# A change to a kernel

A Trainium2 kernel in raw Bass for eight cores. Each change is traced through the code before it is run; then its result is given, and at the end why.

## The inputs

From the reference program:

~~~python
kernel_name = 'mk_cond_resid_d1_seqx_r2_7c2c72'
_drawn_inputs = setup_inputs
def setup_inputs(seed: int=0):
    np.random.seed(seed)
    _w = jnp.asarray
    def _rec_inputs():
        import jax
        import jax.numpy as jnp
        _rk = jax.random.key(seed)
        x = 7.22e-05 + 1 * jax.random.normal(jax.random.fold_in(_rk, 1), (32, 512, 512), jnp.float32)
        _lenS = 512 - jax.random.randint(jax.random.fold_in(_rk, 7), (32,), 0, max(1, 512 // 4) + 1, jnp.int32)
        _lenS2 = 512 - jax.random.randint(jax.random.fold_in(_rk, 8), (32,), 0, max(1, 512 // 4) + 1, jnp.int32)
        cond_512 = 0.0061147 + 1.02565 * jax.random.normal(jax.random.fold_in(_rk, 11), (32, 256), jnp.float32)
        return (x, cond_512)
    x, cond_512 = _rec_inputs()
    def _L0_cond_setup():
        import jax, jax.numpy as jnp
        import numpy as np
        import math
        HEAD_NUM = 16
        EPS = 1e-08
        def modulated_linear(x, s, aff_w, aff_b, w, b):
            style = s @ aff_w.T + aff_b
            w_mod = w[None, :, :] * style[:, None, :]
            demod = jax.lax.rsqrt(jnp.sum(w_mod * w_mod, axis=2) + EPS)
            w_mod = w_mod * demod[:, :, None]
            return jnp.einsum('bni,boi->bno', x, w_mod) + b
        key = jax.random.key(seed)
        ks = jax.random.split(key, 6)
        B, N, F, S = (8, 512, 512, 256)
        return {'x': jax.random.normal(ks[0], (B, N, F), dtype=jnp.float32), 's': jax.random.normal(ks[1], (B, S), dtype=jnp.float32), 'k_aff_w': jax.random.normal(ks[2], (F, S), dtype=jnp.float32) * 0.02, 'k_aff_b': jnp.ones((F,), dtype=jnp.float32), 'k_w': jax.random.normal(ks[3], (F, F), dtype=jnp.float32) * 0.02, 'k_b': jnp.zeros((F,), dtype=jnp.float32), 'o_aff_w': jax.random.normal(ks[4], (F, S), dtype=jnp.float32) * 0.02, 'o_aff_b': jnp.ones((F,), dtype=jnp.float32), 'o_w': jax.random.normal(ks[5], (F, F), dtype=jnp.float32) * 0.02, 'o_b': jnp.zeros((F,), dtype=jnp.float32)}
    _L0_cond_all = _L0_cond_setup()
    _L0_cond_in = {k: v for k, v in _L0_cond_all.items() if k in ('k_aff_w', 'k_aff_b', 'k_w', 'k_b', 'o_aff_w', 'o_aff_b', 'o_w', 'o_b')}
    del _L0_cond_all
    return {'x': x, 'cond_512': cond_512, 'L0_cond_k_aff_w': _L0_cond_in['k_aff_w'], 'L0_cond_k_aff_b': _L0_cond_in['k_aff_b'], 'L0_cond_k_w': _L0_cond_in['k_w'], 'L0_cond_k_b': _L0_cond_in['k_b'], 'L0_cond_o_aff_w': _L0_cond_in['o_aff_w'], 'L0_cond_o_aff_b': _L0_cond_in['o_aff_b'], 'L0_cond_o_w': _L0_cond_in['o_w'], 'L0_cond_o_b': _L0_cond_in['o_b']}
def setup_inputs(seed=0):
    import zlib
    import numpy as np
    out = dict(_drawn_inputs(seed))
    spreads = {'L0_cond_k_aff_b': (1.0, 0.2),
     'L0_cond_k_b': (0.0, 0.1),
     'L0_cond_o_aff_b': (1.0, 0.2),
     'L0_cond_o_b': (0.0, 0.1)}
    factors = {}
    for name, (base, spread) in spreads.items():
        noise = np.random.default_rng([zlib.crc32(name.encode()), seed]).standard_normal(out[name].shape)
        drawn = base * np.exp(spread * noise) if base else spread * noise
        out[name] = jnp.asarray(drawn.astype(out[name].dtype))
    for name, factor in factors.items():
        out[name] = (out[name] * factor).astype(out[name].dtype)
    return out
~~~

## The kernel

This version passes the check below. Parts that the changes do not touch are left out, as marked.

~~~python
from contextlib import ExitStack
import concourse.bass as bass
from concourse import mybir
from concourse.alu_op_type import AluOpType as ALU
F32 = mybir.dt.float32
F32R = mybir.dt.float32r
ACT = mybir.ActivationFunctionType
AX_X = mybir.AxisListType.X
P = 128
CORES = 8
B = 32 // CORES
N, F, S = 512, 512, 256
H, D = 16, 32
C = F // P
SC = S // P
HC = H // C
G = N // P
Q = 4
QT = P // Q
PAIRS = QT // 2
OCT = QT // 8
BLK = 2 * H
NQ = B * Q
SCALE = float(D) ** -0.5
EPS = 1e-8
DMA = 16
AFF_BK, AFF_BO, BIAS_O = (C * n for n in range(3))
BIAS_K = 3 * C
COND = BIAS_K + H
PAIR_MASK = COND + SC * 32
PART = PAIR_MASK + 2
IDENT = PART + B
CONSTS = IDENT + P
HALF = P // 2
ITEMS = [("k", b, c, None) for b in range(B) for c in range(C)]
ITEMS += [("o", b, c, None) for b in range(B - 1) for c in range(C)]
ITEMS += [("o", B - 1, c, half) for half in range(2) for c in range(C)]
FIRST_O = B * C
LAST_O = FIRST_O + (B - 1) * C
ROUNDS = NQ // 2
FILLS = [[5, 6, 7], [8, 9], [10, 11], [12, 13], [14, 15, 16], [17, 18, 19], [20, 21, 22], [23, 24, 25]]
AFTER = FILLS[-1][-1] + 1
SPLITS = {3: 0, 5: 1}
def in_other_bank(p):
    return 2 <= p < C or p >= AFTER and (p - AFTER) % 4 >= 2
def in_front(p):
    return max((o for o in range(p) if (in_other_bank(o), o % 2) == (in_other_bank(p), p % 2)), default=None)
def place_of(c, hh):
    return C * hh + c
def build(nc, x, consts_in, turn_in, k_aff_t, k_w_t, o_aff_t, o_w_t, out):
# ... lines 51 to 53 left out
    with ExitStack() as ctx:
        def sb(name, shape, dtype=F32):
            return ctx.enter_context(nc.sbuf_tensor(name, shape, dtype))
        consts = sb("consts", [P, CONSTS])
# ... lines 58 to 65 left out
        demod_k = sb("demod_k", [P, H, B])
# ... lines 67 to 69 left out
        small = sb("small", [P, 1])
        xs = sb("xs", [P, B, C, N])
        split = sb("split", [P, 2, 2, C, N], F32R)
        kt = sb("kt", [P, 2, P, H])
        kd = sb("kd", [P, G, 2 * PAIRS, BLK])
        vs = sb("vs", [P, Q * OCT, P])
        ex = sb("ex", [P, 2, 512])
# ... lines 77 to 90 left out
        oc_last = oc[:, :, :, :].rearrange("p g c t -> p (g c t)").rearrange("p (s g c t) -> p s g c t", s=2, g=G, c=C)
        ident = consts[:, IDENT:IDENT + P]
        cond = consts[:, COND:COND + SC * 32].rearrange("p (k b) -> p k b", k=SC)
        part = consts[:, PART:PART + B]
        pair_mask = consts[:, PAIR_MASK:PAIR_MASK + 2]
        names = """
            consts_loaded turn_loaded aff_o_loaded wo_loaded zeroed
            style_k_ps style_o_ps var_k_ps turned_k_ps var_o_ps wk_squared wo_squared wo_hi wo_lo
            padded parts_ps parts_out factors_k factors_o root_k root_o split_hi split_lo proj_ps
            wk_act wk_pool half_ps kt_act kt_dve kd_dve kd_act kd_landed s_ps v_ps
            max_ready shifted exp_ready sum_ready inv_ready inv_masked
            prob_ready turned pt_act pt_dve pt_pool vs_ready av_ps ot_ready x_biased o_out stored""".split()
        s = {name: ctx.enter_context(nc.semaphore(name)) for name in names}
        def sems(name, count):
            return [ctx.enter_context(nc.semaphore(f"{name}{n}")) for n in range(count)]
        aff_k_loaded = sems("aff_k_loaded", 2)
        wk_loaded = sems("wk_loaded", C)
        x0_loaded = sems("x0_loaded", C)
        x_loaded = sems("x_loaded", B)
        oc_landed = sems("oc_landed", B + 1)
        oc_pool = sems("oc_pool", B + 1)
        def bank_pair(name):
            return ctx.enter_context(nc.psum_tensor(name, [P, 2, 512], F32))
        ps_p = bank_pair("ps_p")
        ps_s = bank_pair("ps_s")
        ps_v = bank_pair("ps_v")
        ps_a = bank_pair("ps_a")
        REGROUP = [(hh, g) for g in range(G) for hh in range(HC)]
        OF_POOL = [hg for n, hg in enumerate(REGROUP) if n in (3, 6, 9, 11, 13, 15)]
        OF_SP = [hg for hg in REGROUP if hg not in OF_POOL]
        def by_group(tile):
            return tile.rearrange("p (g t) -> p g t", g=G)
        def half_of(tile, half):
            return by_group(tile)[:, :, HALF * half:HALF * half + HALF]
        def kd_dma(eng, r, g):
            rows, slot, k = slice(32 * g, 32 * g + 32), 2 * r // Q % 2, 2 * r % Q
            return eng.dma_start(kd[rows, g, :, :].rearrange("p n f -> p (n f)"),
                                 kt[rows, slot, QT * k:QT * k + 2 * QT, :].rearrange("p t h -> p (t h)"))
        def oc_dma(eng, b, hh, g):
            return eng.dma_start(oc[32 * hh:32 * hh + 32, g, :, :], ot[32 * g:32 * g + 32, b % 2, HC * hh:HC * hh + HC, :])
        def oc_last_dma(eng, half, hh, g):
            return eng.dma_start(oc_last[32 * hh:32 * hh + 32, half, g, :, :],
                                 ot_last[32 * g:32 * g + 32, half, HC * hh:HC * hh + HC, :])
        def operand(b, i, half):
            return oc[:, :, i, :] if half is None else oc_last[:, half, :, i, :]
        def bank_of(p):
            return (ps_a if in_other_bank(p) else ps_p)[:, p % 2, :]
        def late_bank(p):
            return (ps_v if p < 2 else ps_s)[:, p % 2, :]
        block = ctx.enter_context(nc.Block())
        @block.sync
        def _(sp):
            def load():
                affine = k_aff_t.rearrange("(k p) i -> p k i", p=P)
                sp.dma_start(aff_k[:, :, 0:F // 2], affine[:, :, 0:F // 2]).then_inc(aff_k_loaded[0], DMA)
                sp.dma_start(consts[:, :], consts_in).then_inc(s["consts_loaded"], DMA)
                for c in range(2):
                    sp.dma_start(wk[:, c, :], wk_v[c]).then_inc(wk_loaded[c], DMA)
                    sp.dma_start(xs[:, 0, c, :], x_v[0, c]).then_inc(x0_loaded[c], DMA)
                sp.dma_start(aff_k[:, :, F // 2:F], affine[:, :, F // 2:F]).then_inc(aff_k_loaded[1], DMA)
                for c in range(2, C):
                    sp.dma_start(wk[:, c, :], wk_v[c]).then_inc(wk_loaded[c], DMA)
                for c in range(2, C):
                    sp.dma_start(xs[:, 0, c, :], x_v[0, c]).then_inc(x0_loaded[c], DMA)
                sp.dma_start(to_group[:, :, :], turn_in).then_inc(s["turn_loaded"], DMA)
                sp.wait_ge(s["half_ps"], 2)
                sp.dma_start(xs[:, 1, :, :], x_v[1].rearrange("c p n -> p c n")).then_inc(x_loaded[1], DMA)
                sp.wait_ge(s["proj_ps"], 1)
                sp.dma_start(wo_t[:, :, :], o_w_t.rearrange("(c p) o -> p c o", p=P)).then_inc(s["wo_loaded"], DMA)
                sp.dma_start(aff_o[:, :, :], o_aff_t.rearrange("(k p) i -> p k i", p=P)).then_inc(s["aff_o_loaded"], DMA)
            def load_x(b):
                sp.dma_start(xs[:, b, :, :], x_v[b].rearrange("c p n -> p c n")).then_inc(x_loaded[b], DMA)
            def diagonal(r):
                sp.wait_ge(s["kt_act"], C * (2 * r // Q) + C)
                if r == 1:
                    sp.wait_ge(s["kt_dve"], C)
                sp.wait_ge(s["s_ps"], 2 * r)
                for g in range(G):
                    kd_dma(sp, r, g).then_inc(s["kd_landed"], DMA)
            def regroup_out(b):
                sp.wait_ge(s["ot_ready"], Q * b + Q)
                if b == 0:
                    sp.wait_ge(s["wo_lo"], C)
                    sp.wait_ge(s["wo_squared"], C)
                else:
                    sp.wait_ge(s["split_lo"], C * b)
                for hh, g in OF_SP:
                    oc_dma(sp, b, hh, g).then_inc(oc_landed[b], DMA)
            def regroup_last(half):
                sp.wait_ge(s["ot_ready"], NQ - 2 + 2 * half)
                if half == 0:
                    sp.wait_ge(s["split_lo"], C * (B - 1))
                for hh, g in OF_SP:
                    oc_last_dma(sp, half, hh, g).then_inc(oc_landed[B - 1 + half], DMA)
            def store(b, c):
                done = C * b + c + 1 if b < B - 1 else C * B + c + 1
                sp.wait_ge(s["o_out"], done)
                sp.dma_start(out_v[b, c], xs[:, b, c, :]).then_inc(s["stored"], DMA)
            load()
            sp.wait_ge(s["s_ps"], 1)
            load_x(2)
            diagonal(1)
# ... lines 193 to 208 left out
            store(1, C - 1)
            regroup_last(1)
            for b in range(2, B):
                for c in range(C):
                    store(b, c)
            sp.wait_ge(s["stored"], B * C * DMA)
        @block.tensor
        def _(pe):
            def warm_up(bank, count):
                pe.wait_ge(s["padded"], 1)
                zeros = ex[:, 0, 0:2 * P]
                for _ in range(count):
                    nc.tensor.matmul(bank[:, 0:2 * P], zeros[:, 0:P], zeros, start=True, stop=True)
            def style_k(bank, half):
                if half == 0:
                    pe.wait_ge(s["consts_loaded"], DMA)
                pe.wait_ge(aff_k_loaded[half], DMA)
                for c in range(2 * half, 2 * half + 2):
                    for k in range(SC):
                        last = nc.tensor.matmul(bank[:, B * c:B * c + B], aff_k[:, k, P * c:P * c + P],
                                                cond[:, k, 0:B], start=(k == 0), stop=(k == SC - 1))
                last.then_inc(s["style_k_ps"], 1)
            def style_o(bank):
                pe.wait_ge(s["aff_o_loaded"], DMA)
                for c in range(C):
                    for k in range(SC):
                        last = nc.tensor.matmul(bank[:, B * c:B * c + B], aff_o[:, k, P * c:P * c + P],
                                                cond[:, k, 0:B], start=(k == 0), stop=(k == SC - 1))
                last.then_inc(s["style_o_ps"], 1)
            def partial_rows(bank, chunks, columns, rows):
                for k in range(chunks):
                    last = nc.tensor.matmul(bank[32 * k:32 * k + 32, :], columns[:, k, :], rows[:, k, :],
                                            start=True, stop=True)
                last.then_inc(s["parts_ps"], 1)
            def sum_parts(n, chunks, rows, bank, done):
                pe.wait_ge(s["parts_out"], n)
                used = slice(0, 32 * chunks)
                for c in range(C):
                    last = nc.tensor.matmul(bank[:, B * c:B * c + B], rows[used, P * c:P * c + P], part[used, :],
                                            start=True, stop=True)
                last.then_inc(s[done], 1)
            def turn_variance(bank):
                pe.wait_ge(s["turn_loaded"], DMA)
                pe.wait_ge(s["factors_k"], 5)
                for hh in range(HC):
                    last = nc.tensor.matmul(bank[:, C * B * hh:C * B * hh + C * B], to_group[:, hh, :],
                                            var_k[:, :, :].rearrange("p c b -> p (c b)"), start=True, stop=True)
                last.then_inc(s["turned_k_ps"], 1)
            def bank_free(p):
                o = in_front(p)
                if p in (AFTER + 2, AFTER + 3):
                    pe.wait_ge(s["ot_ready"], NQ - 2 + p % 2 + 1)
                elif o < FIRST_O:
                    pe.wait_ge(s["kt_act"], o + 1)
                else:
                    pe.wait_ge(s["o_out"], o - FIRST_O + 1)
            def keys(p):
                _, b, c, _ = ITEMS[p]
                bank = bank_of(p)
                bank_free(p)
                if c == 0:
                    pe.wait_ge(s["wk_pool"], C * b)
                    pe.wait_ge(x_loaded[b], DMA)
                for hh in range(HC):
                    for i in range(C):
                        for g in range(G):
                            last = nc.tensor.matmul(bank[32 * g:32 * g + 32, P * hh:P * hh + P],
                                                    wk_of[:, b % 2, i, P * c + D * hh:P * c + D * hh + D],
                                                    xs[:, b, i, P * g:P * g + P], start=(i == 0), stop=(i == C - 1))
                last.then_inc(s["proj_ps"], 1)
            def first_keys(p, half):
                bank = bank_of(p) if half == 0 else late_bank(p)
                for hh in range(HC):
                    for i in range(2 * half, 2 * half + 2):
                        if p == 0 and hh == 0:
                            pe.wait_ge(s["wk_act"], i + 1)
                            pe.wait_ge(x0_loaded[i], DMA)
                        for g in range(G):
                            last = nc.tensor.matmul(bank[32 * g:32 * g + 32, P * hh:P * hh + P],
                                                    wk_of[:, 0, i, P * p + D * hh:P * p + D * hh + D],
                                                    xs[:, 0, i, P * g:P * g + P], start=(i % 2 == 0), stop=(i % 2 == 1))
                last.then_inc(s["half_ps" if half == 0 else "proj_ps"], 1)
            def outputs(p):
                _, b, c, half = ITEMS[p]
                bank = bank_of(p)
                if half is not None:
                    bank = bank[:, 0:G * HALF]
                operands = C * b + (C if half else 0)
                bank_free(p)
                for i in range(C):
                    if c == 0:
                        pe.wait_ge(s["split_lo"], operands + i + 1)
                        if b == 0:
                            pe.wait_ge(s["wo_lo"], i + 1)
                    for a, d in ((0, 0), (0, 1), (1, 0)):
                        moving = split[:, b % 2, d, i, :]
                        if half is not None:
                            moving = half_of(moving, half)
                        last = nc.tensor.matmul(bank, wo[:, a, i, P * c:P * c + P], moving,
                                                start=(i == 0 and a == d), stop=(i == C - 1 and a == 1))
                last.then_inc(s["proj_ps"], 1)
            def projection(p):
                if p < FIRST_O:
                    keys(p)
                else:
                    outputs(p)
            def scores(q):
                b, k = divmod(q, Q)
                if q < 2:
                    pe.wait_ge(s[("kd_dve", "kd_act")[q]], 1)
                else:
                    pe.wait_ge(s["kd_landed"], q // 2 * G * DMA)
                if q >= 2:
                    pe.wait_ge(s["shifted"], q - 1)
                for u in range(OCT):
                    for pair in range(4):
                        tok = QT * k + 8 * u + 2 * pair
                        last = nc.tensor.matmul(
                            ps_s[32 * pair:32 * pair + 32, q % 2, P * u:P * u + P],
                            kt[:, b % 2, tok:tok + 2, :].rearrange("p t h -> p (t h)"),
                            kd[:, :, PAIRS * (q % 2) + 4 * u + pair, :], start=True, stop=True)
                last.then_inc(s["s_ps"], 1)
            def values(q):
                b, k = divmod(q, Q)
                if q >= 2:
                    pe.wait_ge(s["vs_ready"], q - 1)
                for u in range(OCT):
                    tok = QT * k + 8 * u
                    last = nc.tensor.transpose(ps_v[:, q % 2, P * u:P * u + P],
                                               kt[:, b % 2, tok:tok + 8, :].rearrange("p t h -> p (t h)"), ident)
                last.then_inc(s["v_ps"], 1)
            def attention(q):
                k = q % Q
# ... lines 342 to 348 left out
                    pe.wait_ge(s["factors_o"], 3)
                for u in range(OCT):
                    for g in range(G):
                        last = nc.tensor.matmul(ps_a[32 * g:32 * g + 32, q % 2, P * u:P * u + P],
                                                vs[:, OCT * k + u, 32 * g:32 * g + 32], pt[:, q % 2, g, u, :],
                                                start=True, stop=True)
                last.then_inc(s["av_ps"], 1)
            warm_up(ps_s[:, 1, :], 7)
            style_k(ps_v[:, 0, :], 0)
            warm_up(ps_s[:, 1, :], 16)
            first_keys(0, 0)
            style_k(ps_v[:, 0, :], 1)
            first_keys(1, 0)
            pe.wait_ge(s["factors_k"], 4)
            pe.wait_ge(s["wk_squared"], C)
            partial_rows(ps_v[:, 1, :], C, style_sq[:, 0, :, :], wk_sq)
            first_keys(2, 0)
            sum_parts(1, C, ex[:, 0, :], ps_s[:, 0, :], "var_k_ps")
            first_keys(3, 0)
            turn_variance(ps_s[:, 1, :])
            first_keys(0, 1)
            first_keys(1, 1)
            first_keys(2, 1)
            pe.wait_ge(s["factors_k"], 9)
            first_keys(3, 1)
            keys(C)
            for r in range(ROUNDS):
                scores(2 * r)
                scores(2 * r + 1)
                values(2 * r)
                values(2 * r + 1)
                if r == 0:
                    style_o(ps_a[:, 0, :])
                    projection(FILLS[0][0])
# ... lines 383 to 399 left out
        def _(act):
            def wo_high(i):
                nc.scalar.activation(wo[:, 0, i, :], wo_t[:, i, :], ACT.Copy).then_inc(s["wo_hi"], 1)
            def scale_wk(i):
                act.wait_ge(wk_loaded[i], DMA)
                act.wait_ge(s["factors_k"], 1 + i // 2 * 2)
                nc.scalar.activation(wk_of[:, 0, i, :], wk[:, i, :], ACT.Copy,
                                     scale=style[:, 0, i, 0:1]).then_inc(s["wk_act"], 1)
            def split_high(b, i, half=None):
                dst = split[:, b % 2, 0, i, :]
                dst = by_group(dst) if half is None else half_of(dst, half)
                nc.scalar.activation(dst, operand(b, i, half), ACT.Copy,
                                     scale=style[:, 1, i, b:b + 1]).then_inc(s["split_hi"], 1)
            def slot_free(b):
                if b >= 2:
                    act.wait_ge(s["proj_ps"], FIRST_O + C * (b - 1))
            def split_out(b, i):
                if i == 0:
                    slot_free(b)
                    act.wait_ge(oc_landed[b], len(OF_SP) * DMA)
                    act.wait_ge(oc_pool[b], len(OF_POOL) * DMA)
                split_high(b, i)
            def split_last_out(half):
                b = B - 1
                if half == 0:
                    slot_free(b)
                act.wait_ge(oc_landed[b + half], len(OF_SP) * DMA)
                act.wait_ge(oc_pool[b + half], len(OF_POOL) * DMA)
                for i in range(C):
                    split_high(b, i, half)
            def keys_out(p):
                _, b, c, _ = ITEMS[p]
                if b == 0:
                    act.wait_ge(s["half_ps"], p + 1)
                else:
                    act.wait_ge(s["proj_ps"], p + 1)
                if b >= 2:
                    act.wait_ge(s["v_ps"], Q * (b - 1))
                for hh in range(HC):
                    n = place_of(c, hh)
                    last = nc.scalar.activation(kt[:, b % 2, :, n], bank_of(p)[:, P * hh:P * hh + P], ACT.Identity,
                                                bias=consts[:, BIAS_K + n:BIAS_K + n + 1],
                                                scale=demod_k[:, n, b:b + 1])
                last.then_inc(s["kt_act"], 1)
            def first_diagonal(q):
                act.wait_ge(s["zeroed"], 1)
                act.wait_ge(s["kt_dve"], C)
                for g in range(G):
                    rows = slice(32 * g, 32 * g + 32)
                    last = nc.scalar.activation(
                        kd[rows, g, PAIRS * q:PAIRS * q + PAIRS, :],
                        kt[rows, 0, QT * q:QT * q + QT, :].rearrange("p t h -> p (t h)").rearrange(
                            "p (n f) -> p n f", n=PAIRS), ACT.Copy)
                last.then_inc(s["kd_act"], 1)
            def load_sqrt():
                act.wait_ge(s["padded"], 1)
                nc.scalar.activation(small[:, :], ex[:, 0, 0:1], ACT.Sqrt)
            def load_exp():
                nc.scalar.activation(small[:, :], consts[:, BIAS_O:BIAS_O + 1], ACT.Exp)
            def parts_out(n, bank, rows):
                act.wait_ge(s["parts_ps"], n)
                nc.scalar.activation(rows, bank, ACT.Copy).then_inc(s["parts_out"], 1)
            def exps(q):
                act.wait_ge(s["shifted"], q + 1)
                nc.scalar.activation(ex[:, q % 2, :], ex[:, q % 2, :], ACT.Exp, scale=SCALE).then_inc(s["exp_ready"], 1)
            def spread(q):
                act.wait_ge(s["turned"], q + 1)
                if q == 0:
                    act.wait_ge(s["zeroed"], 2)
                if q >= 2:
                    act.wait_ge(s["av_ps"], q - 1)
                for pair in range(2):
                    rows = slice(32 * pair, 32 * pair + 32)
                    last = nc.scalar.activation(
                        pt[rows, q % 2, :, :, 32 * pair:32 * pair + 32].rearrange("p g u f -> p u g f"),
                        turned[rows, q % 2, :].rearrange("p (u g f) -> p u g f", u=OCT, g=G), ACT.Copy)
                last.then_inc(s["pt_act"], 1)
            def values_out(q):
                k = q % Q
                act.wait_ge(s["v_ps"], q + 1)
                if q >= Q:
                    act.wait_ge(s["av_ps"], q - Q + 1)
                nc.scalar.activation(vs[:, OCT * k:OCT * k + OCT, :],
                                     ps_v[:, q % 2, :].rearrange("p (u f) -> p u f", u=OCT),
                                     ACT.Copy).then_inc(s["vs_ready"], 1)
            def attention_out(q):
                b, k = divmod(q, Q)
                act.wait_ge(s["av_ps"], q + 1)
                if k == 0 and b >= 2:
                    act.wait_ge(oc_landed[b - 2], len(OF_SP) * DMA)
                    act.wait_ge(oc_pool[b - 2], len(OF_POOL) * DMA)
                if b < B - 1:
                    dst = ot[:, b % 2, :, QT * k:QT * k + QT]
# ... lines 493 to 497 left out
            load_sqrt()
            act.wait_ge(s["consts_loaded"], DMA)
            for i in range(C):
                scale_wk(i)
            parts_out(1, ps_v[:, 1, :], ex[:, 0, :])
            act.wait_ge(s["turned_k_ps"], 1)
            nc.scalar.activation(root_of_k[:, :, :].rearrange("p h b -> p (h b)"), ps_s[:, 1, 0:H * B],
                                 ACT.Sqrt).then_inc(s["root_k"], 1)
            load_exp()
            act.wait_ge(s["factors_k"], 9)
            for p in range(C):
                keys_out(p)
            first_diagonal(1)
            keys_out(C)
            for r in range(ROUNDS):
                q0, q1 = 2 * r, 2 * r + 1
                exps(q0)
                exps(q1)
                values_out(q0)
                values_out(q1)
# ... lines 518 to 529 left out
                if r == 1:
                    act.wait_ge(s["factors_o"], 3)
                    nc.scalar.activation(root_of_o[:, :, :], var_o[:, :, :], ACT.Sqrt).then_inc(s["root_o"], 1)
                    load_exp()
                if r in SPLITS:
# ... lines 535 to 539 left out
                if r == 0:
                    act.wait_ge(s["wo_loaded"], DMA)
                    for i in range(C):
                        wo_high(i)
# ... lines 544 to 548 left out
        def _(dve):
            def wo_low(i):
                dve.wait_ge(s["wo_hi"], i + 1)
                nc.vector.tensor_tensor(wo[:, 1, i, :], wo_t[:, i, :], wo[:, 0, i, :].bitcast(F32),
                                        ALU.subtract).then_inc(s["wo_lo"], 1)
            def split_low(b, i, half=None):
                high, low = split[:, b % 2, 0, i, :], split[:, b % 2, 1, i, :]
                high, low = (by_group(t) if half is None else half_of(t, half) for t in (high, low))
                dve.wait_ge(s["split_hi"], C * b + (C if half else 0) + i + 1)
                nc.vector.scalar_tensor_tensor(out=low, in0=operand(b, i, half), scalar=style[:, 1, i, b:b + 1],
                                               in1=high.bitcast(F32),
                                               op0=ALU.mult, op1=ALU.subtract).then_inc(s["split_lo"], 1)
            def styles(m, bank, chunks, done, n):
                bias = consts[:, (AFF_BK, AFF_BO)[m]:(AFF_BK, AFF_BO)[m] + C]
                cols = slice(B * chunks.start, B * chunks.stop)
                nc.vector.tensor_tensor(style[:, m, chunks, :], bank[:, cols].rearrange("p (c b) -> p c b", b=B),
                                        bias[:, chunks].unsqueeze(2).to_broadcast([P, chunks.stop - chunks.start, B]),
                                        ALU.add).then_inc(s[done], 1)
                dve.wait_ge(s[done], n)
                nc.vector.tensor_tensor(style_sq[:, m, chunks, 0:B], style[:, m, chunks, :], style[:, m, chunks, :],
                                        ALU.mult).then_inc(s[done], 1)
            def add_eps(var, bank, ready, done):
                dve.wait_ge(s[ready], 1)
                nc.vector.tensor_scalar(var, bank[:, 0:C * B].rearrange("p (c b) -> p c b", c=C),
                                        EPS, None, ALU.add).then_inc(s[done], 1)
            def inverse_root(var, tmp, res, root, done, n):
                dve.wait_ge(s[root], 1)
                nc.vector.reciprocal(res, tmp).then_inc(s[done], 1)
                dve.wait_ge(s[done], n + 1)
                nc.vector.tensor_tensor(tmp, res, res, ALU.mult).then_inc(s[done], 1)
                dve.wait_ge(s[done], n + 2)
                nc.vector.scalar_tensor_tensor(out=tmp, in0=tmp, scalar=-0.5, in1=var,
                                               op0=ALU.mult, op1=ALU.mult).then_inc(s[done], 1)
                dve.wait_ge(s[done], n + 3)
                nc.vector.scalar_tensor_tensor(out=res, in0=tmp, scalar=1.5, in1=res,
                                               op0=ALU.add, op1=ALU.mult).then_inc(s[done], 1)
            def first_keys_out(p):
                _, b, c, _ = ITEMS[p]
                dve.wait_ge(s["proj_ps"], p + 1)
                dve.wait_ge(s["kt_act"], p + 1)
                for hh in range(HC):
                    n = place_of(c, hh)
                    last = nc.vector.scalar_tensor_tensor(out=kt[:, 0, :, n], in0=late_bank(p)[:, P * hh:P * hh + P],
                                                          scalar=demod_k[:, n, b:b + 1], in1=kt[:, 0, :, n],
                                                          op0=ALU.mult, op1=ALU.add)
                last.then_inc(s["kt_dve"], 1)
            def first_diagonal(q):
                dve.wait_ge(s["zeroed"], 1)
                dve.wait_ge(s["kt_dve"], C)
                for g in range(G):
                    rows = slice(32 * g, 32 * g + 32)
                    last = nc.vector.tensor_copy(
                        kd[rows, g, PAIRS * q:PAIRS * q + PAIRS, :],
                        kt[rows, 0, QT * q:QT * q + QT, :].rearrange("p t h -> p (t h)").rearrange(
                            "p (n f) -> p n f", n=PAIRS))
                last.then_inc(s["kd_dve"], 1)
            def by_token(tile):
                return tile.rearrange("p (n j) -> p n j", j=H)
            def across(columns):
                return columns.unsqueeze(2).to_broadcast([P, 32, H])
            def maxima(q):
                r = q % 2
                dve.wait_ge(s["s_ps"], q + 1)
                nc.vector.tensor_reduce(mx[:, r, :], by_token(ps_s[:, r, :]), AX_X, ALU.max).then_inc(s["max_ready"], 1)
            def shift(q):
                r = q % 2
                if q >= 2:
                    dve.wait_ge(s["prob_ready"], q - 1)
                dve.wait_ge(s["max_ready"], q + 1)
                nc.vector.tensor_tensor(by_token(ex[:, r, :]), by_token(ps_s[:, r, :]), across(mx[:, r, :]),
                                        ALU.subtract).then_inc(s["shifted"], 1)
            def sums(q):
                r = q % 2
                dve.wait_ge(s["exp_ready"], q + 1)
                nc.vector.tensor_reduce(mx[:, r, :], by_token(ex[:, r, :]), AX_X, ALU.add).then_inc(s["sum_ready"], 1)
            def inverses(q):
                r = q % 2
                dve.wait_ge(s["sum_ready"], q + 1)
                nc.vector.reciprocal(inv[:, r, :], mx[:, r, :]).then_inc(s["inv_ready"], 1)
            def mask_inverses(q):
                pairs = inv[:, q % 2, :].rearrange("p (n t) -> p n t", t=2)
                dve.wait_ge(s["inv_ready"], q + 1)
                nc.vector.tensor_tensor(pairs, pairs, pair_mask.unsqueeze(1).to_broadcast([P, 16, 2]),
                                        ALU.mult).then_inc(s["inv_masked"], 1)
            def turn(q):
                r = q % 2
                dve.wait_ge(s["prob_ready"], q + 1)
                if q >= 2:
                    dve.wait_ge(s["pt_act"], q - 1)
                    dve.wait_ge(s["pt_pool"], q - 1)
                nc.vector.transpose(turned[:, r, :], prob[:, r, :]).then_inc(s["turned"], 1)
            def spread(q):
                dve.wait_ge(s["turned"], q + 1)
                if q == 0:
                    dve.wait_ge(s["zeroed"], 2)
                if q >= 2:
                    dve.wait_ge(s["av_ps"], q - 1)
                rows = slice(32 * 2, 32 * 2 + 32)
                nc.vector.tensor_copy(
                    pt[rows, q % 2, :, :, 32 * 2:32 * 2 + 32].rearrange("p g u f -> p u g f"),
                    turned[rows, q % 2, :].rearrange("p (u g f) -> p u g f", u=OCT, g=G)).then_inc(s["pt_dve"], 1)
            def finish(p):
                _, b, c, half = ITEMS[p]
                rows = xs[:, b, c, :]
                bank = bank_of(p)
                if half is not None:
                    rows, bank = half_of(rows, half), by_group(bank[:, 0:G * HALF])
                dve.wait_ge(s["proj_ps"], p + 1)
                dve.wait_ge(s["x_biased"], C * b + c + 1)
                nc.vector.scalar_tensor_tensor(out=rows, in0=bank, scalar=demod_o[:, c, b:b + 1], in1=rows,
                                               op0=ALU.mult, op1=ALU.add).then_inc(s["o_out"], 1)
            nc.vector.memset(ex[:, 0, 0:2 * P], 0.0).then_inc(s["padded"], 1)
            nc.vector.memset(style_sq[:, :, :, :], 0.0).then_inc(s["padded"], 1)
            dve.wait_ge(s["padded"], 2)
            dve.wait_ge(s["consts_loaded"], DMA)
            for half in range(2):
                dve.wait_ge(s["style_k_ps"], half + 1)
                styles(0, ps_v[:, 0, :], slice(2 * half, 2 * half + 2), "factors_k", 2 * half + 1)
            add_eps(var_k[:, :, :], ps_s[:, 0, :], "var_k_ps", "factors_k")
            inverse_root(ps_s[:, 1, 0:H * B].rearrange("p (h b) -> p h b", h=H), root_of_k[:, :, :], demod_k[:, :, :],
                         "root_k", "factors_k", 5)
            dve.wait_ge(s["factors_k"], 9)
            for p in range(C):
                first_keys_out(p)
            first_diagonal(0)
            for r in range(ROUNDS):
                q0, q1 = 2 * r, 2 * r + 1
                maxima(q0)
                shift(q0)
                maxima(q1)
                shift(q1)
                if r == 0:
# ... lines 681 to 722 left out
        def _(pool):
            def scale_wk(b, i):
                rows = style[:, 0, i, b:b + 1].to_broadcast([P, F])
                nc.gpsimd.tensor_tensor(wk_of[:, b % 2, i, :], wk[:, i, :], rows, ALU.mult).then_inc(s["wk_pool"], 1)
            def square(w_t, w_sq, i, done):
                nc.gpsimd.tensor_tensor(w_sq[:, i, :], w_t[:, i, :], w_t[:, i, :], ALU.mult).then_inc(s[done], 1)
            def normalize(q):
                r = q % 2
                pool.wait_ge(s["inv_masked"], q + 1)
                if q >= 2:
                    pool.wait_ge(s["turned"], q - 1)
                nc.gpsimd.tensor_tensor(prob[:, r, :].rearrange("p (n j) -> p n j", j=H),
                                        ex[:, r, :].rearrange("p (n j) -> p n j", j=H),
                                        inv[:, r, :].unsqueeze(2).to_broadcast([P, 32, H]),
                                        ALU.mult).then_inc(s["prob_ready"], 1)
            def spread(q):
                pool.wait_ge(s["prob_ready"], q // 2 * 2 + 2)
                pool.wait_ge(s["turned"], q + 1)
                if q >= 2:
                    pool.wait_ge(s["av_ps"], q - 1)
                rows = slice(32 * 3, 32 * 3 + 32)
                nc.gpsimd.tensor_copy(
                    pt[rows, q % 2, :, :, 32 * 3:32 * 3 + 32].rearrange("p g u f -> p u g f"),
                    turned[rows, q % 2, :].rearrange("p (u g f) -> p u g f", u=OCT, g=G)).then_inc(s["pt_pool"], 1)
            def regroup_out(b):
                pool.wait_ge(s["ot_ready"], Q * b + Q)
                if b == 0:
                    pool.wait_ge(s["wo_lo"], C)
                else:
                    pool.wait_ge(s["split_lo"], C * b)
                for hh, g in OF_POOL:
                    oc_dma(pool, b, hh, g).then_inc(oc_pool[b], DMA)
            def regroup_last(half):
                pool.wait_ge(s["ot_ready"], NQ - 2 + 2 * half)
                if half == 0:
                    pool.wait_ge(s["split_lo"], C * (B - 1))
                for hh, g in OF_POOL:
                    oc_last_dma(pool, half, hh, g).then_inc(oc_pool[B - 1 + half], DMA)
            def add_bias(b, c):
                rows = xs[:, b, c, :]
                pool.wait_ge(s["pt_pool"], 2 * (C * b + c) // 4 * 2 + 2)
                pool.wait_ge(s["proj_ps"], C * b + C)
                nc.gpsimd.tensor_tensor(rows, rows, consts[:, BIAS_O + c:BIAS_O + c + 1].to_broadcast([P, N]),
                                        ALU.add).then_inc(s["x_biased"], 1)
            nc.gpsimd.memset(kd[:, :, :, :], 0.0).then_inc(s["zeroed"], 1)
            for i in range(C):
                pool.wait_ge(wk_loaded[i], DMA)
                square(wk, wk_sq, i, "wk_squared")
            pool.wait_ge(s["factors_k"], 3)
            for i in range(C):
                scale_wk(1, i)
# ... lines 774 to 777 left out
            for r in range(ROUNDS):
# ... lines 779 to 786 left out
                if r < 2:
                    pool.wait_ge(s["pt_pool"], 2 * r + 2)
                    pool.wait_ge(s["proj_ps"], C * r + C)
                    for i in range(C):
                        scale_wk(r + 2, i)
# ... lines 792 to 796 left out
def kernel(x, cond_512, L0_cond_k_aff_w, L0_cond_k_aff_b, L0_cond_k_w, L0_cond_k_b,
# ... lines 798 to 801 left out
    def columns(v):
        return np.asarray(v).reshape(-1, P).T
# ... lines 804 to 808 left out
    bias_k = np.tile(np.asarray(L0_cond_k_b).reshape(C, HC, D).transpose(2, 1, 0).reshape(D, H), (G, 1))
# ... lines 810 to 818 left out
    for core in range(CORES):
# ... lines 820 to 822 left out
        consts = np.concatenate([columns(L0_cond_k_aff_b), columns(L0_cond_o_aff_b), columns(L0_cond_o_b),
                                 bias_k, cond_t.reshape(P, -1), pair_mask, part, np.eye(P, dtype=np.float32)], axis=1)
# ... lines 825 to 827 left out
    args = [nc.dram_tensor(f"in_{name}", a.shape, F32, kind="ExternalInput").ap() for name, a in per_core[0].items()]
    out = nc.dram_tensor("out", (B, F, N), F32, kind="ExternalOutput").ap()
# ... lines 830 to 834 left out
~~~

## The check

Each version is built for the chip and then run in the instruction-level simulator with its race detector on. The run must end, and the outputs must be finite and agree with the reference within bounds. A version can fail by a data race, a semaphore race, a deadlock, NaN or inf, wrong values, a read of memory that it has not written, or a refusal by the build. The simulator fills memory that was never written with NaN and refuses most reads of bytes that still belong to an earlier tile. The race detector takes semaphore waits and drains, with what follows from them, as order. Queue order serves between TensorE's matmuls and transposes, except in the row-tile case below; on another engine it does not order a compute instruction's write after an earlier compute instruction's read, whatever the distance. It also counts as data races, when nothing orders them, two engines on one PSUM bank and 32-partition quadrant, reads included; two matmuls from different row tiles of one tiling mode into one bank and quadrant; and two Pool instructions in which different Q7 cores both read or both write the same 16 partitions, the cores being counted from each operand's start partition. A wait on an engine's compute instruction covers its earlier compute instructions. Most reads of SBUF or PSUM bytes last written under another tensor's name are refused, padding included.

## Change 1, to the kernel above

~~~diff
--- before.py
+++ after.py
@@ -97,7 +97,7 @@
             consts_loaded turn_loaded aff_o_loaded wo_loaded zeroed
             style_k_ps style_o_ps var_k_ps turned_k_ps var_o_ps wk_squared wo_squared wo_hi wo_lo
             padded parts_ps parts_out factors_k factors_o root_k root_o split_hi split_lo proj_ps
-            wk_act wk_pool half_ps kt_act kt_dve kd_dve kd_act kd_landed s_ps v_ps
+            wk_act wk_pool kt_act kt_dve kd_dve kd_act kd_landed s_ps v_ps
             max_ready shifted exp_ready sum_ready inv_ready inv_masked
             prob_ready turned pt_act pt_dve pt_pool vs_ready av_ps ot_ready x_biased o_out stored""".split()
         s = {name: ctx.enter_context(nc.semaphore(name)) for name in names}
@@ -135,8 +135,6 @@
             return oc[:, :, i, :] if half is None else oc_last[:, half, :, i, :]
         def bank_of(p):
             return (ps_a if in_other_bank(p) else ps_p)[:, p % 2, :]
-        def late_bank(p):
-            return (ps_v if p < 2 else ps_s)[:, p % 2, :]
         block = ctx.enter_context(nc.Block())
         @block.sync
         def _(sp):
@@ -153,9 +151,9 @@
                 for c in range(2, C):
                     sp.dma_start(xs[:, 0, c, :], x_v[0, c]).then_inc(x0_loaded[c], DMA)
                 sp.dma_start(to_group[:, :, :], turn_in).then_inc(s["turn_loaded"], DMA)
-                sp.wait_ge(s["half_ps"], 2)
+                sp.wait_ge(s["proj_ps"], 1)
                 sp.dma_start(xs[:, 1, :, :], x_v[1].rearrange("c p n -> p c n")).then_inc(x_loaded[1], DMA)
-                sp.wait_ge(s["proj_ps"], 1)
+                sp.wait_ge(s["proj_ps"], 2)
                 sp.dma_start(wo_t[:, :, :], o_w_t.rearrange("(c p) o -> p c o", p=P)).then_inc(s["wo_loaded"], DMA)
                 sp.dma_start(aff_o[:, :, :], o_aff_t.rearrange("(k p) i -> p k i", p=P)).then_inc(s["aff_o_loaded"], DMA)
             def load_x(b):
@@ -260,6 +258,8 @@
                     pe.wait_ge(s["ot_ready"], NQ - 2 + p % 2 + 1)
                 elif o < FIRST_O:
                     pe.wait_ge(s["kt_act"], o + 1)
+                    if o < C:
+                        pe.wait_ge(s["kt_dve"], o + 1)
                 else:
                     pe.wait_ge(s["o_out"], o - FIRST_O + 1)
             def keys(p):
@@ -276,18 +276,18 @@
                                                     wk_of[:, b % 2, i, P * c + D * hh:P * c + D * hh + D],
                                                     xs[:, b, i, P * g:P * g + P], start=(i == 0), stop=(i == C - 1))
                 last.then_inc(s["proj_ps"], 1)
-            def first_keys(p, half):
-                bank = bank_of(p) if half == 0 else late_bank(p)
+            def first_keys(p):
+                bank = bank_of(p)
                 for hh in range(HC):
-                    for i in range(2 * half, 2 * half + 2):
+                    for i in range(C):
                         if p == 0 and hh == 0:
                             pe.wait_ge(s["wk_act"], i + 1)
                             pe.wait_ge(x0_loaded[i], DMA)
                         for g in range(G):
                             last = nc.tensor.matmul(bank[32 * g:32 * g + 32, P * hh:P * hh + P],
                                                     wk_of[:, 0, i, P * p + D * hh:P * p + D * hh + D],
-                                                    xs[:, 0, i, P * g:P * g + P], start=(i % 2 == 0), stop=(i % 2 == 1))
-                last.then_inc(s["half_ps" if half == 0 else "proj_ps"], 1)
+                                                    xs[:, 0, i, P * g:P * g + P], start=(i == 0), stop=(i == C - 1))
+                last.then_inc(s["proj_ps"], 1)
             def outputs(p):
                 _, b, c, half = ITEMS[p]
                 bank = bank_of(p)
@@ -355,22 +355,17 @@
                 last.then_inc(s["av_ps"], 1)
             warm_up(ps_s[:, 1, :], 7)
             style_k(ps_v[:, 0, :], 0)
-            warm_up(ps_s[:, 1, :], 16)
-            first_keys(0, 0)
+            warm_up(ps_s[:, 1, :], 20)
             style_k(ps_v[:, 0, :], 1)
-            first_keys(1, 0)
             pe.wait_ge(s["factors_k"], 4)
             pe.wait_ge(s["wk_squared"], C)
             partial_rows(ps_v[:, 1, :], C, style_sq[:, 0, :, :], wk_sq)
-            first_keys(2, 0)
+            first_keys(0)
             sum_parts(1, C, ex[:, 0, :], ps_s[:, 0, :], "var_k_ps")
-            first_keys(3, 0)
+            first_keys(1)
             turn_variance(ps_s[:, 1, :])
-            first_keys(0, 1)
-            first_keys(1, 1)
-            first_keys(2, 1)
-            pe.wait_ge(s["factors_k"], 9)
-            first_keys(3, 1)
+            first_keys(2)
+            first_keys(3)
             keys(C)
             for r in range(ROUNDS):
                 scores(2 * r)
@@ -429,13 +424,10 @@
                     split_high(b, i, half)
             def keys_out(p):
                 _, b, c, _ = ITEMS[p]
-                if b == 0:
-                    act.wait_ge(s["half_ps"], p + 1)
-                else:
-                    act.wait_ge(s["proj_ps"], p + 1)
+                act.wait_ge(s["proj_ps"], p + 1)
                 if b >= 2:
                     act.wait_ge(s["v_ps"], Q * (b - 1))
-                for hh in range(HC):
+                for hh in range(HC // 2 if b == 0 else HC):
                     n = place_of(c, hh)
                     last = nc.scalar.activation(kt[:, b % 2, :, n], bank_of(p)[:, P * hh:P * hh + P], ACT.Identity,
                                                 bias=consts[:, BIAS_K + n:BIAS_K + n + 1],
@@ -443,6 +435,7 @@
                 last.then_inc(s["kt_act"], 1)
             def first_diagonal(q):
                 act.wait_ge(s["zeroed"], 1)
+                act.wait_ge(s["kt_act"], C)
                 act.wait_ge(s["kt_dve"], C)
                 for g in range(G):
                     rows = slice(32 * g, 32 * g + 32)
@@ -585,15 +578,15 @@
             def first_keys_out(p):
                 _, b, c, _ = ITEMS[p]
                 dve.wait_ge(s["proj_ps"], p + 1)
-                dve.wait_ge(s["kt_act"], p + 1)
-                for hh in range(HC):
+                for hh in range(HC // 2, HC):
                     n = place_of(c, hh)
-                    last = nc.vector.scalar_tensor_tensor(out=kt[:, 0, :, n], in0=late_bank(p)[:, P * hh:P * hh + P],
-                                                          scalar=demod_k[:, n, b:b + 1], in1=kt[:, 0, :, n],
-                                                          op0=ALU.mult, op1=ALU.add)
+                    last = nc.vector.tensor_scalar(kt[:, 0, :, n], bank_of(p)[:, P * hh:P * hh + P],
+                                                   demod_k[:, n, b:b + 1], consts[:, BIAS_K + n:BIAS_K + n + 1],
+                                                   ALU.mult, ALU.add)
                 last.then_inc(s["kt_dve"], 1)
             def first_diagonal(q):
                 dve.wait_ge(s["zeroed"], 1)
+                dve.wait_ge(s["kt_act"], C)
                 dve.wait_ge(s["kt_dve"], C)
                 for g in range(G):
                     rows = slice(32 * g, 32 * g + 32)
~~~

### Trace

1. The diff, in order.
   - Semaphore `half_ps` is dropped.
   - `late_bank` is dropped, so first-item sums no longer use `ps_v` and `ps_s`.
   - In `load`, x[1] waits for `proj_ps` 1, and `wo_t`/`aff_o` wait for `proj_ps` 2.
   - `bank_free` adds `kt_dve >= o + 1` for o < C.
   - `first_keys(p)` runs all four i into `bank_of(p)` and increments `proj_ps`.
   - The PE prologue runs warm_up 20, `style_k` half 1, partial rows, then `first_keys(0)` to `(3)` interleaved with the variance matmuls. The `factors_k` 9 wait goes.
   - `keys_out` for b == 0 handles hh 0 and 1 only and waits on `proj_ps`.
   - ACT's `first_diagonal` adds `kt_act >= C`.
   - DVE's `first_keys_out` handles hh 2 and 3 with `tensor_scalar` from `bank_of(p)`. Its `kt_act` wait goes.
   - DVE's `first_diagonal` adds `kt_act >= C`.

2. Semaphore counts. `proj_ps` still gets one increment per item: 1 to 4 from `first_keys`, 5 from `keys(C)`. Later waits of the form p + 1 keep their meaning. No printed line still names `half_ps`; left-out lines cannot be checked.

3. Can the prologue deadlock?
   - `style_k` half 0 gives `style_k_ps` 1, and DVE raises `factors_k` to 1 and 2.
   - Half 1 needs only the second `aff_k` load, after which `factors_k` reaches 4.
   - ACT's `scale_wk` waits are `factors_k` 1, 1, 3, 3, so `wk_act` reaches 4 without any first key.
   - `partial_rows` needs `wk_squared` 4, which Pool raises from the wk loads alone.
   - `first_keys(0)` needs the `x0_loaded` DMAs, all issued by SP before its `proj_ps` 1 wait.
   - `sum_parts` needs `parts_out`, raised by ACT after `scale_wk`.
   - `turn_variance` needs `factors_k` 5 and `turn_loaded`; the latter is also issued before SP's wait.
   - `keys(4)` has o = 0 and needs `kt_act` 1 and `kt_dve` 1, both reached after `factors_k` 9, which needs `turned_k_ps` only.
   No cycle appears.

4. Accumulation in `first_keys`. For p = 0, hh = 0, i runs 0 to 3 over four g quadrants, start at i = 0 and stop at 3. The next start, hh = 1, comes after the hh = 0 sums are complete. The Trainium skill's PSUM page says a first matmul clears bits and not data over its bank and quadrants, so the finished columns 0 to 127 survive. Arithmetic holds.

5. Is the second `style_k` ordered after DVE's first read of its bank? Both halves write `ps_v[:, 0, :]`: half 0 columns 0 to 7, half 1 columns 8 to 15. After `style_k_ps` reaches 1, `styles` reads `bank[:, cols]` with columns 0 to 7 and then increments `factors_k` to 1.
   - Before the change, `first_keys(0, 0)` stood between the two halves. It waited for `wk_act` 1; `scale_wk(0)` waits for `factors_k` 1. So PE wrote half 1 only after DVE's read.
   - After the change, PE goes from half 0 through `warm_up(ps_s[:, 1, :], 20)` to half 1. Its waits are `padded` 1, already met, and `aff_k_loaded[1]`, a DMA increment that follows from SP alone. Neither follows from `factors_k`.
   - The 20 warm-up matmuls write another bank and take time, but time is not order.
   So a TensorE write and a VectorE read of bank `ps_v[:, 0]`, all four quadrants, are unordered. Disjoint columns do not help: the check counts bank and quadrant. This is a data race.

6. Are ACT and DVE apart on the first items' banks? Take p = 0, bank `ps_p[:, 0]`, 512 fp32, one 2 KiB bank.
   - ACT: `act.wait_ge(s["proj_ps"], p + 1)`, then reads columns 0 to 127 and 128 to 255 on 128 partitions.
   - DVE: `dve.wait_ge(s["proj_ps"], p + 1)`, then reads columns 256 to 383 and 384 to 511 on 128 partitions.
   - Both also stand behind `factors_k` 9 (ACT before its loop, DVE before its own), so both start from about the same event.
   - The removed `kt_act >= p + 1` wait has no substitute here; formerly DVE also read a different bank through `late_bank`.
   Between ACT's item-0 reads and DVE's item-0 reads, neither waits for `kt_act` or `kt_dve`. The same holds at p = 1 (`ps_p[:, 1]`), 2 (`ps_a[:, 0]`) and 3 (`ps_a[:, 1]`). By the PSUM page, ScalarE read with VectorE read in one bank and quadrant raises a collision, even on disjoint columns. A second bank conflict.

7. Output columns of kt: `place_of(c, hh)` is 4·hh + c. ACT writes n = c and 4 + c, DVE 8 + c and 12 + c; over four items all 16 are written once, with disjoint bytes. The new `tensor_scalar` has one PSUM tensor input and two [P, 1] fp32 pointer scalars of one dtype, which is legal. Bias and demod are the right columns, so values are right if accesses do not collide.

8. Reuse of the banks. `keys(4)` overwrites `ps_p[:, 0]` after `kt_act` 1 and `kt_dve` 1, covering both readers. `style_o` in `ps_a[:, 0]` follows `scores(0)`, which waits for `kd_dve` 1; DVE's diagonal waits for `kt_act` 4 and `kt_dve` 4. Ordered. `scores(0)` into `ps_s[:, 0]` and `scores(1)` into `ps_s[:, 1]` follow the same chain, after `add_eps` and `inverse_root`. Ordered too.

9. SP's loads: x[1] writes a separate xs slot. `wo_t` and `aff_o` are declared in left-out lines, so whether they share storage cannot be told.

10. Two unordered pairs remain. The first met is PE's second `style_k` against DVE's first `styles` read in `ps_v[:, 0]`; the second is ACT against DVE on every first-key bank. The second lacks order on every schedule and both engines are released together. No deadlock or build fault precedes them. A data race is the forecast.

Verdict before the run: it fails with a data race (chance of passing: 3 in 100).

### Result

The version failed with a data race.

~~~text
PsumBankConflict: PSUM bank conflict (core 0): PE WRITE(ps_v) and the earlier DVE READ(ps_v) both use PSUM bank 4, partitions 0-31, and nothing orders them: the earlier instruction is DVE instruction #3 and engine PE is only synchronized with DVE instructions through #1.
Prior Instruction I-2656 : DVE TensorTensor wait:S[style_k_ps]>=1 out=[dt.float32@style_set:[[32, 128], [1, 8]]] in=[dt.float32@ps_v_set:[[1024, 128], [1, 8]], dt.float32@consts_set:[[226, 128], [1, 2], [0, 4]]] op=AluOpType.add  update:S[factors_k]++1
Current Instruction I-246 :  PE Matmult wait:S[aff_k_loaded1]>=16 out=[dt.float32@ps_v_set+8:[[1024, 128], [1, 4]]] in=[dt.float32@consts_set+28:[[226, 128], [1, 4]], dt.float32@vs_set+256:[[2048, 128], [1, 128]]] start_tensor_calc=True stop_tensor_calc=False tile_size=(128, 128) tile_position=(0, 0) 
~~~

## Trying a fix

Step 5 found this: PE's `style_k` half 1 writes `ps_v+8` in bank 4 while DVE #3 reads columns 0-7; PE knows DVE only through #1. A `factors_k` 1 wait is owed. Step 6's ACT/DVE bank conflict needs `kt_act >= p + 1` back in `first_keys_out`.

~~~diff
--- before.py
+++ after.py
@@ -222,4 +222,6 @@
                     pe.wait_ge(s["consts_loaded"], DMA)
                 pe.wait_ge(aff_k_loaded[half], DMA)
+                if half == 1:
+                    pe.wait_ge(s["factors_k"], 1)
                 for c in range(2 * half, 2 * half + 2):
                     for k in range(SC):
@@ -579,4 +581,5 @@
                 _, b, c, _ = ITEMS[p]
                 dve.wait_ge(s["proj_ps"], p + 1)
+                dve.wait_ge(s["kt_act"], p + 1)
                 for hh in range(HC // 2, HC):
                     n = place_of(c, hh)
~~~

DVE raises `factors_k` to 1 on the very read in conflict, needing only `style_k_ps` 1, so no cycle arises. ACT's `keys_out` never waits for DVE on items 0 to 3, so the `kt_act` wait ends; ACT's next item uses another bank. The split of columns and the single bank per item stay. The risk left is storage shared in left-out lines, since `wo_t` now loads after `proj_ps` 2, before `turn_variance` is known complete. Chance of passing: 84 in 100.

The patched version failed with a data race.

~~~text
RaceCondition: Single-core race (core 0)
WRITE(ex) without proper synchronization with prior op READ(ex) which is Activation instruction #1, but this WRITE is only synchronized with Activation instructions through #0.
Prior Instruction I-2326 : ACT Activation wait:S[padded]>=1 out=[dt.float32@small_set:[[1, 128], [1, 1]]] in=[dt.float32@ex_set:[[1024, 128], [1, 1]], 0, 1, 0] func=ActivationFunctionType.Sqrt 
Current Instruction I-2341 : ACT Activation wait:S[parts_ps]>=1 out=[dt.float32@ex_set:[[1024, 128], [1, 512]]] in=[dt.float32@ps_v_set+512:[[1024, 128], [1, 512]], 0, 1, 0] func=ActivationFunctionType.Copy  update:S[parts_out]++1
~~~

### A second try, on top of the first

The first fault is gone; one it hid now shows, outside the trace. ACT's `load_sqrt` (I-2326) reads `ex[:, 0, 0:1]`; `parts_out(1, ...)` (I-2341) overwrites it after `parts_ps` 1. Before the change `first_keys(0, 0)` made PE wait for `wk_act` ahead of `partial_rows`, so `parts_ps` carried ACT's finished work. Now `first_keys(0)` follows `partial_rows`, and nothing covers Activation #1. Waiting for `wk_act` C before `parts_out` covers the read and keeps the new PE order. The same lost order stands in `load`: `proj_ps` 1 used to follow `turn_variance`, but 2 precedes it. If `wo_t` or `aff_o` likely shares storage read there, it races; `proj_ps` 3 restores that order.

~~~diff
--- before.py
+++ after.py
@@ -154,5 +154,5 @@
                 sp.wait_ge(s["proj_ps"], 1)
                 sp.dma_start(xs[:, 1, :, :], x_v[1].rearrange("c p n -> p c n")).then_inc(x_loaded[1], DMA)
-                sp.wait_ge(s["proj_ps"], 2)
+                sp.wait_ge(s["proj_ps"], 3)
                 sp.dma_start(wo_t[:, :, :], o_w_t.rearrange("(c p) o -> p c o", p=P)).then_inc(s["wo_loaded"], DMA)
                 sp.dma_start(aff_o[:, :, :], o_aff_t.rearrange("(k p) i -> p k i", p=P)).then_inc(s["aff_o_loaded"], DMA)
@@ -495,4 +495,5 @@
             for i in range(C):
                 scale_wk(i)
+            act.wait_ge(s["wk_act"], C)
             parts_out(1, ps_v[:, 1, :], ex[:, 0, :])
             act.wait_ge(s["turned_k_ps"], 1)
~~~

The four `scale_wk` instructions follow `load_sqrt` on ACT, so `wk_act` C covers its read. They need only DMAs and `factors_k` 3, so ACT cannot hold itself up. Of SP's work, `first_keys(2)` needs only loads issued before the SP wait, so count 3 is reached. Later PE increments already follow `wk_act` 4. The remaining risk is a left-out line that leaned on the old early first keys. Chance of passing: 85 in 100.

The patched version passed the check.

The pass confirms that no race is left on the simulated schedule; the patched version was not run on a chip. It adds more order than the read of `ex` needs: `wk_act` 1 would cover it. `proj_ps` 3 guards storage guessed from left-out lines, so whether it is needed is open. No run tested that hunk alone, nor the `kt_act` wait alone. That wait gives up ACT's and DVE's overlap within each first item, which one shared bank does not allow. The column split stays.

## Why change 1 failed

Two rules decide the case. By the check and the Trainium skill's PSUM page, two engines on one bank and quadrant need an order, whatever the columns. By the check, queue order on an engine other than TensorE does not order a compute instruction's write after an earlier compute instruction's read.

In the passing kernel one call protected both places. `first_keys(0, 0)` stood before the second half of `style_k` and before `partial_rows`, and its `wk_act` 1 wait followed both DVE's first add, through `scale_wk(0)`, and ACT's `load_sqrt`. Moving it took both orders away.

On a chip nothing holds PE back but time: if the accesses overlap, the bank collides, with error 1004 and mostly wrong data for the reader. Not run on a chip.

The trace in hindsight. The forecast was right. Step 5 decided it, with the pair, bank and columns that the message reports. Step 6's second conflict, ACT and DVE both reading `bank_of(p)`, is real by the printed waits, but no later run reported it, since the first try already closed it. Step 10 is false where it says that two unordered pairs remain: ACT's read and later write of `ex` were a third, which showed once the first fault was gone. Step 9 left storage behind left-out lines open. The patched version passes with `proj_ps` 3 in place of 2, so the result does not settle that. Step 8's orderings stand in the patched version, which passed.

To carry over. When instructions that carry waits are moved, list the waits inside the moved call and check what else each of them ordered, such as a later PE write after another engine's read of the same PSUM bank, or another engine's own later write that leaned on a PE semaphore. Disjoint columns and warm-up matmuls give no order.
